# A change to a kernel

A Trainium2 kernel in Tile for eight cores. Each change is traced through the code before it is run; then its result is given, and at the end why.

## The kernel

This version passes the check below.

~~~python
import concourse.bass as bass
import concourse.tile as tile
from concourse import mybir
from concourse.libnrt import PhysicalAddress, get_dma_mask_from_physical, logical_to_physical_core_id
F32, BF16, U32 = mybir.dt.float32, mybir.dt.bfloat16, mybir.dt.uint32
AF, ALU, AX = mybir.ActivationFunctionType, mybir.AluOpType, mybir.AxisListType
POOL = mybir.EngineType.Pool
SHIFT = 30.0
EPS = 1e-5
def input_shard_spec():
    grp = ("core_b", "hbm")
    return {
        "L0_attn_x": ("core_a", grp, None),
        "L0_attn_Wq": (grp, None, None),
        "L0_attn_bq": (grp, None),
        "L0_attn_Wk": (grp, None, None),
        "L0_attn_bk": (grp, None),
        "L0_attn_Wv": (grp, None, None),
        "L0_attn_bv": (grp, None),
    }
def bcast(ap, pos, n):
    a = list(ap.ap)
    a.insert(pos, [0, n])
    return bass.AP(tensor=ap.tensor, offset=ap.offset, ap=a)
def peers(arm):
    base = arm.logical - arm.logical % 8
    out = []
    for r in range(8):
        phys = logical_to_physical_core_id(base + r, arm.node_id_4, trn_type="TRN2")
        out.append((PhysicalAddress.from_phys(phys, node_id=arm.node_id_4), phys))
    return arm.logical % 8, out
def split_engines(mask, taken, n):
    mine = [e for e in range(16) if (mask & ~taken) >> e & 1][:n]
    assert len(mine) == n
    return sum(1 << e for e in mine)
def kernel(tc: tile.TileContext, ins: dict, outs: list) -> None:
    nc = tc.nc
    out = outs[0]
    x = ins["L0_attn_x"]
    with (
        tc.tile_pool(name="const", bufs=1) as cp,
        tc.tile_pool(name="work", bufs=2) as wp,
        tc.tile_pool(name="pt", bufs=4) as ptp,
        tc.tile_pool(name="ps_s", bufs=2, space=bass.MemoryType.PSUM) as ps_s,
        tc.tile_pool(name="ps_a", bufs=1, space=bass.MemoryType.PSUM) as ps_a,
        tc.tile_pool(name="ps_m", bufs=2, space=bass.MemoryType.PSUM) as ps_m,
        tc.tile_pool(name="ps_o", bufs=1, space=bass.MemoryType.PSUM) as ps_o,
    ):
        xT = cp.tile([128, 4, 2, 256], BF16, name="xT")
        y_rx = [cp.tile([128, 256], BF16, name=f"y_rx{c}") for c in range(2)]
        out_rx = cp.tile([128, 8, 2, 256], BF16, name="out_rx")
        nc.gpsimd.memset(out_rx[:].bitcast(U32), 0)
        with tc.collective(
            replica_groups=[list(range(8))],
            shared_outs=[xT[:], y_rx[0][:], y_rx[1][:], out_rx[:]],
            sems=5,
        ) as cc:
            body(tc, nc, cc, ins, out, cp, wp, ptp, ps_s, ps_a, ps_m, ps_o, xT, y_rx, out_rx)
def body(tc, nc, cc, ins, out, cp, wp, ptp, ps_s, ps_a, ps_m, ps_o, xT, y_rx, out_rx):
    s_x, s_y, s_o = cc.sems[0], cc.sems[1:3], cc.sems[3:5]
    x_sb = cp.tile([128, 2, 256], BF16, name="x_sb")
    for t in range(2):
        (nc.sync if t == 0 else nc.scalar).dma_start(out=x_sb[:, t, :], in_=ins["L0_attn_x"][0, t * 128:(t + 1) * 128, :])
    wq = cp.tile([128, 2, 4, 32], BF16, name="wq")
    wk = cp.tile([128, 2, 4, 32], BF16, name="wk")
    wv = cp.tile([128, 2, 4, 16], BF16, name="wv")
    bqk = cp.tile([128, 2], BF16, name="bqk")
    nc.vector.memset(wq[:].bitcast(U32), 0)
    nc.vector.memset(wk[:].bitcast(U32), 0)
    nc.vector.memset(bqk[:], 0.0)
    for k in range(2):
        nc.sync.dma_start(out=wk[:, k, :, 0:16], in_=ins["L0_attn_Wk"][:, k * 128:(k + 1) * 128, :].rearrange("h p d -> p h d"))
        nc.scalar.dma_start(out=wq[:, k, :, 0:16], in_=ins["L0_attn_Wq"][:, k * 128:(k + 1) * 128, :].rearrange("h p d -> p h d"))
    for h in range(4):
        nc.gpsimd.dma_start(out=bqk[32 * h:32 * h + 16, 0:1], in_=ins["L0_attn_bq"][h, :].rearrange("(d one) -> d one", one=1))
        nc.gpsimd.dma_start(out=bqk[32 * h:32 * h + 16, 1:2], in_=ins["L0_attn_bk"][h, :].rearrange("(d one) -> d one", one=1))
    for k in range(2):
        nc.sync.dma_start(out=wv[:, k, :, :], in_=ins["L0_attn_Wv"][:, k * 128:(k + 1) * 128, :].rearrange("h p d -> p h d"))
    wr = cp.tile([128, 2, 8], BF16, name="wr")
    nc.sync.dma_start(out=wr[:], in_=ins["L0_ffn_Wr"][:, :].rearrange("(k p) e -> p k e", p=128))
    bv = cp.tile([128, 64], BF16, name="bv")
    nc.gpsimd.dma_start(out=bv[:], in_=bcast(ins["L0_attn_bv"][:, :].rearrange("h d -> (h d)"), 0, 128))
    bo = cp.tile([128, 256], BF16, name="bo")
    nc.gpsimd.dma_start(out=bo[:], in_=bcast(ins["L0_attn_bo"][:], 0, 128))
    wg, wu, wd = [], [], []
    wo = cp.tile([128, 2, 256], BF16, name="wo")
    for e in range(8):
        for lst, nm in ((wg, "Wg"), (wu, "Wu"), (wd, "Wd")):
            w = cp.tile([128, 2, 256], BF16, name=f"{nm}{e}")
            nc.sync.dma_start(out=w[:], in_=ins[f"L0_ffn_{nm}"][e, :, :].rearrange("(k p) n -> p k n", p=128))
            lst.append(w)
        if e == 2:
            nc.sync.dma_start(out=wo[:], in_=ins["L0_attn_Wo"][:, :].rearrange("(k p) n -> p k n", p=128))
    ident = cp.tile([128, 128], BF16, name="ident")
    nc.vector.memset(ident[:], 1.0)
    nc.gpsimd.affine_select(out=ident[:], in_=ident[:], pattern=[[1, 128]], compare_op=ALU.is_equal, fill=0.0, base=0, channel_multiplier=-1)
    qz = [cp.tile([128, 4, 512], BF16, name=f"qz{c}") for c in range(2)]
    for c in range(2):
        nc.gpsimd.memset(qz[c][:].bitcast(U32), 0)
    vaug = cp.tile([128, 8, 4, 17], BF16, name="vaug")
    nc.gpsimd.memset(vaug[:], 1.0)
    iota8 = cp.tile([128, 8], F32, name="iota8")
    nc.gpsimd.iota(iota8[:], pattern=[[1, 8]], base=0, channel_multiplier=0, allow_small_or_imprecise_dtypes=True)
    nshift = cp.tile([128, 1], F32, name="nshift")
    nc.vector.memset(nshift[:], -SHIFT)
    ones = cp.tile([128, 128], BF16, name="ones")
    nc.vector.memset(ones[:], 1.0)
    xr = cp.tile([128, 2, 256], BF16, name="xr")
    pr = ps_m.tile([128, 2, 256], BF16, tag="m")
    for t in range(2):
        for k in range(2):
            nc.tensor.transpose(pr[:, k, t * 128:(t + 1) * 128], x_sb[:, t, k * 128:(k + 1) * 128], ident[:])
    nc.scalar.copy(xr[:], pr[:])
    stats = cp.tile([128, 2, 6], F32, name="stats")
    mv = cp.tile([128, 2, 2], F32, name="mv")
    rstd = cp.tile([128, 2], F32, name="rstd")
    xn = cp.tile([128, 2, 256], BF16, name="xn")
    for t in range(2):
        nc.vector.bn_stats(stats[:, t, :], x_sb[:, t, :])
        nc.vector.bn_aggr(mv[:, t, :], stats[:, t, :])
    nc.vector.tensor_scalar(out=rstd[:], in0=mv[:, :, 1], scalar1=EPS, scalar2=None, op0=ALU.add)
    nc.scalar.activation(out=rstd[:], in_=rstd[:], func=AF.Sqrt)
    nc.vector.reciprocal(rstd[:], rstd[:])
    for t in range(2):
        nc.vector.tensor_scalar(out=xn[:, t, :], in0=x_sb[:, t, :], scalar1=mv[:, t, 0:1], scalar2=rstd[:, t:t + 1], op0=ALU.subtract, op1=ALU.mult)
    xmine = cp.tile([128, 2, 256], BF16, name="xmine")
    pt = ps_m.tile([128, 2, 256], BF16, tag="m")
    for t in range(2):
        for k in range(2):
            nc.tensor.transpose(pt[:, k, t * 128:(t + 1) * 128], xn[:, t, k * 128:(k + 1) * 128], ident[:])
    nc.vector.tensor_copy(xmine[:], pt[:])
    for arm in tc.SwitchCoreId([POOL], n=256):
        r, pa = peers(arm)
        me = pa[r][1]
        tr, taken = [], 0
        for g in range(4):
            to, phys = pa[r - r % 4 + g]
            m = split_engines(get_dma_mask_from_physical(me, phys), taken, 4)
            taken |= m
            tr.append(bass.RemoteDMATransfer(dma_engine_mask=m, srcs=[xmine[:]], dsts=[bass.Dst(xT[:, r % 4, :, :], rid=to.rid, pnc=to.pnc, write_sem=s_x.sem)]))
        cc.remote_dma_fused(tr)
    cc.wait_inc(s_x, 16, acquire=[xT[:]])
    pl = ps_m.tile([128, 3, 8], F32, tag="m")
    for c in range(2):
        for k in range(2):
            nc.tensor.matmul(pl[:, c, :], lhsT=xr[:, k, c * 128:(c + 1) * 128], rhs=wr[:, k, :], start=(k == 0), stop=(k == 1))
    for k in range(2):
        nc.tensor.matmul(pl[:, 2, :], lhsT=ones[:], rhs=wr[:, k, :], start=(k == 0), stop=(k == 1))
    cs = cp.tile([128, 8], F32, name="cs")
    nc.vector.tensor_copy(cs[:], pl[:, 2, :])
    lg = cp.tile([128, 2, 8], F32, name="lg")
    nmean = cp.tile([128, 2], F32, name="nmean")
    nc.vector.tensor_scalar(out=nmean[:], in0=mv[:, :, 0], scalar1=-1.0, scalar2=None, op0=ALU.mult)
    for c in range(2):
        nc.vector.scalar_tensor_tensor(out=lg[:, c, :], in0=cs[:], scalar=nmean[:, c:c + 1], in1=pl[:, c, :], op0=ALU.mult, op1=ALU.add)
        nc.vector.tensor_scalar(out=lg[:, c, :], in0=lg[:, c, :], scalar1=rstd[:, c:c + 1], scalar2=None, op0=ALU.mult)
    top = cp.tile([128, 2, 8], F32, name="top")
    idx = cp.tile([128, 2, 8], U32, name="idx")
    for c in range(2):
        nc.vector.max_with_indices(out_max=top[:, c, :], out_indices=idx[:, c, :], in_=lg[:, c, :])
    idf = cp.tile([128, 2, 2], F32, name="idf")
    nc.vector.tensor_copy(idf[:], idx[:, :, 0:2])
    wt = cp.tile([128, 2, 2], F32, name="wt")
    nc.vector.tensor_tensor(out=wt[:, :, 1], in0=top[:, :, 1], in1=top[:, :, 0], op=ALU.subtract)
    nc.scalar.activation(out=wt[:, :, 1], in_=wt[:, :, 1], func=AF.Exp)
    den = cp.tile([128, 2], F32, name="den")
    nc.vector.tensor_scalar(out=den[:], in0=wt[:, :, 1], scalar1=1.0, scalar2=2.0, op0=ALU.add, op1=ALU.mult)
    nc.vector.reciprocal(wt[:, :, 0], den[:])
    nc.vector.tensor_tensor(out=wt[:, :, 1], in0=wt[:, :, 1], in1=wt[:, :, 0], op=ALU.mult)
    we = cp.tile([128, 2, 8], F32, name="we")
    we2 = cp.tile([128, 2, 8], F32, name="we2")
    web = cp.tile([128, 2, 8], BF16, name="web")
    for c in range(2):
        nc.vector.tensor_scalar(out=we[:, c, :], in0=iota8[:], scalar1=idf[:, c, 0:1], scalar2=wt[:, c, 0:1], op0=ALU.is_equal, op1=ALU.mult)
        nc.vector.tensor_scalar(out=we2[:, c, :], in0=iota8[:], scalar1=idf[:, c, 1:2], scalar2=wt[:, c, 1:2], op0=ALU.is_equal, op1=ALU.mult)
    nc.vector.tensor_tensor(out=web[:], in0=we[:], in1=we2[:], op=ALU.add)
    wb = cp.tile([128, 8, 256], BF16, name="wb")
    xw = []
    for q in range(4):
        pw = ps_m.tile([128, 2, 256], F32, tag="m")
        for j in range(2):
            for c in range(2):
                nc.tensor.matmul(pw[:, j, c * 128:(c + 1) * 128], lhsT=web[:, c, 2 * q + j:2 * q + j + 1].to_broadcast([128, 128]), rhs=ident[:], start=True, stop=True)
        nc.scalar.copy(wb[:, 2 * q:2 * q + 2, :], pw[:])
        for j in range(2):
            t = cp.tile([128, 2, 256], BF16, name=f"xw{2 * q + j}")
            nc.gpsimd.tensor_tensor(out=t[:], in0=xmine[:], in1=bcast(wb[:, 2 * q + j, :], 1, 2), op=ALU.mult)
            xw.append(t)
    xbo = cp.tile([128, 2, 256], F32, name="xbo")
    nc.gpsimd.tensor_tensor(out=xbo[:], in0=x_sb[:], in1=bcast(bo[:], 1, 2), op=ALU.add)
    bqf = cp.tile([128, 2], F32, name="bqf")
    nc.vector.tensor_copy(bqf[:], bqk[:])
    kT = cp.tile([128, 1024], BF16, name="kT")
    def do_k(j):
        p = ps_m.tile([128, 512], F32, tag="m")
        for k in range(2):
            nc.tensor.matmul(p[:], lhsT=wk[:, k, :, :], rhs=xT[:, 2 * j:2 * j + 2, k, :], start=(k == 0), stop=(k == 1))
        nc.scalar.activation(out=kT[:, j * 512:(j + 1) * 512], in_=p[:], func=AF.Identity, bias=bqf[:, 1:2])
    def do_q(c):
        p = ps_m.tile([128, 512], F32, tag="m")
        for k in range(2):
            nc.tensor.matmul(p[:], lhsT=wq[:, k, :, :], rhs=xT[:, :, k, c * 128:(c + 1) * 128], start=(k == 0), stop=(k == 1))
        for h in range(4):
            sl = slice(32 * h, 32 * h + 32)
            nc.vector.tensor_scalar(out=qz[c][sl, h, :], in0=p[sl, :], scalar1=bqf[sl, 0:1], scalar2=None, op0=ALU.add)
    def do_v():
        p = ps_m.tile([128, 8, 64], F32, tag="m")
        for t in range(8):
            for k in range(2):
                nc.tensor.matmul(p[:, t, :], lhsT=xT[:, t // 2, k, (t % 2) * 128:(t % 2) * 128 + 128], rhs=wv[:, k, :, :], start=(k == 0), stop=(k == 1))
        nc.vector.tensor_tensor(out=vaug[:, :, :, 0:16], in0=p[:].rearrange("p t (h d) -> p t h d", h=4), in1=bcast(bv[:].rearrange("p (h d) -> p h d", h=4), 1, 8), op=ALU.add)
    do_k(0)
    do_q(0)
    do_v()
    do_k(1)
    do_q(1)
    mo = ps_o.tile([128, 2, 256], F32, name="mo")
    state = {"first": True}
    def acc_mo(c, lhsT, rhs):
        nc.tensor.matmul(mo[:, c, :], lhsT=lhsT, rhs=rhs, start=state["first"], stop=True, skip_group_check=True)
        state["first"] = False
    def moe_piece(e, m):
        p = ps_m.tile([128, 2, 256], F32, tag="m")
        for k in range(2):
            nc.tensor.matmul(p[:, 0, :], lhsT=wg[e][:, k, m * 128:(m + 1) * 128], rhs=xmine[:, k, :], start=(k == 0), stop=(k == 1))
        for k in range(2):
            nc.tensor.matmul(p[:, 1, :], lhsT=wu[e][:, k, m * 128:(m + 1) * 128], rhs=xw[e][:, k, :], start=(k == 0), stop=(k == 1))
        th = wp.tile([128, 256], BF16, tag="th")
        nc.scalar.activation(out=th[:], in_=p[:, 0, :], func=AF.Tanh, scale=0.5)
        h = wp.tile([128, 256], F32, tag="h")
        nc.vector.scalar_tensor_tensor(out=h[:], in0=th[:], scalar=1.0, in1=p[:, 0, :], op0=ALU.add, op1=ALU.mult)
        a = wp.tile([128, 256], BF16, tag="a")
        nc.vector.scalar_tensor_tensor(out=a[:], in0=h[:], scalar=14.0, in1=p[:, 1, :], op0=ALU.min, op1=ALU.mult)
        for c in range(2):
            acc_mo(c, a[:, c * 128:(c + 1) * 128], wd[e][:, m, :])
    pieces = [(e, m) for e in range(8) for m in range(2)]
    def attn_steps(c):
        acc = ps_a.tile([128, 4, 68], F32, tag="acc")
        first = True
        for kb in range(7 + c):
            i0 = max(0, (kb - c + 1) // 2)
            n = 4 - i0
            diag = 2 * i0 + c == kb
            hs = 2 if n > 2 else 4
            st = 512 if n > 2 else n * 128
            for h0 in range(0, 4, hs):
                s = ps_s.tile([128, hs, st], F32, tag="s")
                for hh in range(hs):
                    nc.tensor.matmul(s[:, hh, 0:n * 128], lhsT=kT[:, kb * 128:(kb + 1) * 128], rhs=qz[c][:, h0 + hh, i0 * 128:512], start=True, stop=True)
                p = ptp.tile([128, hs, n * 128], BF16, tag="p")
                nc.scalar.activation(out=p[:], in_=s[:, :, 0:n * 128], func=AF.Exp, bias=nshift[:], scale=0.25)
                if diag:
                    nc.gpsimd.affine_select(out=p[:, :, 0:128], in_=p[:, :, 0:128], pattern=[[0, hs], [1, 128]], compare_op=ALU.is_ge, fill=0.0, base=0, channel_multiplier=-1)
                for hh in range(hs):
                    h = h0 + hh
                    for i in range(n):
                        nc.tensor.matmul(acc[:, i0 + i, h * 17:(h + 1) * 17], lhsT=p[:, hh, i * 128:(i + 1) * 128], rhs=vaug[:, kb, h, :], start=first, stop=True, skip_group_check=True)
                        first = False
                yield
        a4 = acc[:].rearrange("p i (h e) -> p (i h) e", e=17)
        rec = wp.tile([128, 16], F32, tag="rec")
        nc.vector.reciprocal(rec[:], a4[:, :, 16])
        y = wp.tile([128, 4, 64], BF16, tag="y")
        nc.vector.tensor_tensor(out=y[:].rearrange("p i (h d) -> p (i h) d", d=16), in0=a4[:, :, 0:16], in1=bcast(rec[:], 2, 16), op=ALU.mult)
        for arm in tc.SwitchCoreId([POOL], n=256):
            r, pa = peers(arm)
            me = pa[r][1]
            g = r % 4
            tr, taken = [], 0
            for i in range(4):
                to, phys = pa[r - g + i]
                m = split_engines(get_dma_mask_from_physical(me, phys), taken, 4)
                taken |= m
                tr.append(bass.RemoteDMATransfer(dma_engine_mask=m, srcs=[y[:, i, :]], dsts=[bass.Dst(y_rx[c][:, 64 * g:64 * g + 64], rid=to.rid, pnc=to.pnc, write_sem=s_y[c].sem)]))
            cc.remote_dma_fused(tr)
        cc.wait_inc(s_y[c], 16, acquire=[y_rx[c][:]])
    ov = out.rearrange("b (g c p) d -> p (b g) c d", g=4, c=2)
    out_sb = cp.tile([128, 2, 256], BF16, name="out_sb")
    def finish(c):
        p = ps_m.tile([128, 2, 128], BF16, tag="m")
        for k in range(2):
            nc.tensor.transpose(p[:, k, :], y_rx[c][:, k * 128:(k + 1) * 128], ident[:])
        yT = wp.tile([128, 2, 128], BF16, tag="yT")
        nc.vector.tensor_copy(yT[:], p[:])
        for k in range(2):
            acc_mo(c, yT[:, k, :], wo[:, k, :])
        nc.vector.tensor_tensor(out=out_sb[:, c, :], in0=mo[:, c, :], in1=xbo[:, c, :], op=ALU.add)
        for arm in tc.SwitchCoreId([POOL], n=256):
            r, pa = peers(arm)
            me = pa[r][1]
            to, phys = pa[0]
            m = split_engines(get_dma_mask_from_physical(me, phys), 0, 8)
            cc.remote_dma_fused([bass.RemoteDMATransfer(dma_engine_mask=m, srcs=[out_sb[:, c, :]], dsts=[bass.Dst(out_rx[:, r, c, :], rid=to.rid, pnc=to.pnc, write_sem=s_o[c].sem)])])
            if r == 0:
                cc.wait_inc(s_o[c], 64, acquire=[out_rx[:]])
        nc.sync.dma_start(out=ov[:, :, c, :], in_=out_rx[:, :, c, :])
    done = 0
    for c in range(2):
        for _ in attn_steps(c):
            for _ in range(1):
                if done < len(pieces):
                    moe_piece(*pieces[done])
                    done += 1
        while c == 0 and done < 11:
            moe_piece(*pieces[done])
            done += 1
    while done < len(pieces):
        moe_piece(*pieces[done])
        done += 1
    for c in range(2):
        finish(c)
~~~

## The check

Each version is built for the chip and then run in the instruction-level simulator with its race detector on. The run must end, and the outputs must be finite and agree with the reference within bounds. A version can fail by a data race, a semaphore race, a deadlock, NaN or inf, wrong values, a read of memory that it has not written, or a refusal by the build. The simulator fills memory that was never written with NaN and refuses most reads of bytes that still belong to an earlier tile. Tile gives a tile its slot at its first write; tiles of one tag take their slots in the order in which the code first writes them, while other ready work may be reordered; a deadlock over slots is found when the kernel is built.

## Change 1, to the kernel above

~~~diff
--- before.py
+++ after.py
@@ -5,7 +5,7 @@
 F32, BF16, U32 = mybir.dt.float32, mybir.dt.bfloat16, mybir.dt.uint32
 AF, ALU, AX = mybir.ActivationFunctionType, mybir.AluOpType, mybir.AxisListType
 POOL = mybir.EngineType.Pool
-SHIFT = 30.0
+SHIFT = 26.0
 EPS = 1e-5
 def input_shard_spec():
     grp = ("core_b", "hbm")
@@ -49,7 +49,8 @@
         xT = cp.tile([128, 4, 2, 256], BF16, name="xT")
         y_rx = [cp.tile([128, 256], BF16, name=f"y_rx{c}") for c in range(2)]
         out_rx = cp.tile([128, 8, 2, 256], BF16, name="out_rx")
-        nc.gpsimd.memset(out_rx[:].bitcast(U32), 0)
+        nc.gpsimd.memset(out_rx[:, 0:4].bitcast(U32), 0)
+        nc.vector.memset(out_rx[:, 4:8].bitcast(U32), 0)
         with tc.collective(
             replica_groups=[list(range(8))],
             shared_outs=[xT[:], y_rx[0][:], y_rx[1][:], out_rx[:]],
@@ -61,59 +62,59 @@
     x_sb = cp.tile([128, 2, 256], BF16, name="x_sb")
     for t in range(2):
         (nc.sync if t == 0 else nc.scalar).dma_start(out=x_sb[:, t, :], in_=ins["L0_attn_x"][0, t * 128:(t + 1) * 128, :])
+    scr = cp.tile([128, 2], F32, name="scr")
+    nc.vector.memset(scr[:], 1.0)
+    nc.scalar.activation(out=scr[:, 0:1], in_=scr[:, 1:2], func=AF.Sqrt)
     wq = cp.tile([128, 2, 4, 32], BF16, name="wq")
     wk = cp.tile([128, 2, 4, 32], BF16, name="wk")
     wv = cp.tile([128, 2, 4, 16], BF16, name="wv")
-    bqk = cp.tile([128, 2], BF16, name="bqk")
+    brow = cp.tile([1, 2, 4, 32], BF16, name="brow")
+    ident = cp.tile([128, 128], BF16, name="ident")
+    nc.vector.memset(ident[:], 1.0)
+    nc.gpsimd.affine_select(out=ident[:], in_=ident[:], pattern=[[1, 128]], compare_op=ALU.is_equal, fill=0.0, base=0, channel_multiplier=-1)
     nc.vector.memset(wq[:].bitcast(U32), 0)
     nc.vector.memset(wk[:].bitcast(U32), 0)
-    nc.vector.memset(bqk[:], 0.0)
+    nc.vector.memset(brow[:].bitcast(U32), 0)
     for k in range(2):
         nc.sync.dma_start(out=wk[:, k, :, 0:16], in_=ins["L0_attn_Wk"][:, k * 128:(k + 1) * 128, :].rearrange("h p d -> p h d"))
         nc.scalar.dma_start(out=wq[:, k, :, 0:16], in_=ins["L0_attn_Wq"][:, k * 128:(k + 1) * 128, :].rearrange("h p d -> p h d"))
-    for h in range(4):
-        nc.gpsimd.dma_start(out=bqk[32 * h:32 * h + 16, 0:1], in_=ins["L0_attn_bq"][h, :].rearrange("(d one) -> d one", one=1))
-        nc.gpsimd.dma_start(out=bqk[32 * h:32 * h + 16, 1:2], in_=ins["L0_attn_bk"][h, :].rearrange("(d one) -> d one", one=1))
+    wr = cp.tile([128, 2, 8], BF16, name="wr")
+    nc.sync.dma_start(out=wr[:], in_=ins["L0_ffn_Wr"][:, :].rearrange("(k p) e -> p k e", p=128))
+    nc.sync.dma_start(out=brow[:, 0, :, 0:16], in_=ins["L0_attn_bq"][:, :].rearrange("(one h) d -> one h d", one=1))
+    nc.sync.dma_start(out=brow[:, 1, :, 0:16], in_=ins["L0_attn_bk"][:, :].rearrange("(one h) d -> one h d", one=1))
     for k in range(2):
         nc.sync.dma_start(out=wv[:, k, :, :], in_=ins["L0_attn_Wv"][:, k * 128:(k + 1) * 128, :].rearrange("h p d -> p h d"))
-    wr = cp.tile([128, 2, 8], BF16, name="wr")
-    nc.sync.dma_start(out=wr[:], in_=ins["L0_ffn_Wr"][:, :].rearrange("(k p) e -> p k e", p=128))
     bv = cp.tile([128, 64], BF16, name="bv")
-    nc.gpsimd.dma_start(out=bv[:], in_=bcast(ins["L0_attn_bv"][:, :].rearrange("h d -> (h d)"), 0, 128))
-    bo = cp.tile([128, 256], BF16, name="bo")
-    nc.gpsimd.dma_start(out=bo[:], in_=bcast(ins["L0_attn_bo"][:], 0, 128))
+    nc.sync.dma_start(out=bv[:], in_=bcast(ins["L0_attn_bv"][:, :].rearrange("h d -> (h d)"), 0, 128))
     wg, wu, wd = [], [], []
     wo = cp.tile([128, 2, 256], BF16, name="wo")
-    for e in range(8):
+    bo = cp.tile([128, 256], BF16, name="bo")
+    for e in range(0, 8, 2):
         for lst, nm in ((wg, "Wg"), (wu, "Wu"), (wd, "Wd")):
-            w = cp.tile([128, 2, 256], BF16, name=f"{nm}{e}")
-            nc.sync.dma_start(out=w[:], in_=ins[f"L0_ffn_{nm}"][e, :, :].rearrange("(k p) n -> p k n", p=128))
-            lst.append(w)
-        if e == 2:
-            nc.sync.dma_start(out=wo[:], in_=ins["L0_attn_Wo"][:, :].rearrange("(k p) n -> p k n", p=128))
-    ident = cp.tile([128, 128], BF16, name="ident")
-    nc.vector.memset(ident[:], 1.0)
-    nc.gpsimd.affine_select(out=ident[:], in_=ident[:], pattern=[[1, 128]], compare_op=ALU.is_equal, fill=0.0, base=0, channel_multiplier=-1)
+            w = cp.tile([128, 2, 2, 256], BF16, name=f"{nm}{e}")
+            for j in range(2):
+                nc.sync.dma_start(out=w[:, j], in_=ins[f"L0_ffn_{nm}"][e + j, :, :].rearrange("(k p) n -> p k n", p=128))
+                lst.append(w[:, j])
+    nc.sync.dma_start(out=bo[:], in_=bcast(ins["L0_attn_bo"][:], 0, 128))
+    nc.sync.dma_start(out=wo[:], in_=ins["L0_attn_Wo"][:, :].rearrange("(k p) n -> p k n", p=128))
     qz = [cp.tile([128, 4, 512], BF16, name=f"qz{c}") for c in range(2)]
     for c in range(2):
         nc.gpsimd.memset(qz[c][:].bitcast(U32), 0)
     vaug = cp.tile([128, 8, 4, 17], BF16, name="vaug")
-    nc.gpsimd.memset(vaug[:], 1.0)
+    nc.vector.memset(vaug[:, :, :, 16:17], 1.0)
     iota8 = cp.tile([128, 8], F32, name="iota8")
-    nc.gpsimd.iota(iota8[:], pattern=[[1, 8]], base=0, channel_multiplier=0, allow_small_or_imprecise_dtypes=True)
+    for e in range(8):
+        nc.vector.memset(iota8[:, e:e + 1], float(e))
     nshift = cp.tile([128, 1], F32, name="nshift")
     nc.vector.memset(nshift[:], -SHIFT)
     ones = cp.tile([128, 128], BF16, name="ones")
     nc.vector.memset(ones[:], 1.0)
-    xr = cp.tile([128, 2, 256], BF16, name="xr")
-    pr = ps_m.tile([128, 2, 256], BF16, tag="m")
-    for t in range(2):
-        for k in range(2):
-            nc.tensor.transpose(pr[:, k, t * 128:(t + 1) * 128], x_sb[:, t, k * 128:(k + 1) * 128], ident[:])
-    nc.scalar.copy(xr[:], pr[:])
+    tri = cp.tile([128, 128], BF16, name="tri")
+    nc.gpsimd.affine_select(out=tri[:], in_=ones[:], pattern=[[1, 128]], compare_op=ALU.is_ge, fill=0.0, base=0, channel_multiplier=-1)
     stats = cp.tile([128, 2, 6], F32, name="stats")
     mv = cp.tile([128, 2, 2], F32, name="mv")
     rstd = cp.tile([128, 2], F32, name="rstd")
+    nmean = cp.tile([128, 2], F32, name="nmean")
     xn = cp.tile([128, 2, 256], BF16, name="xn")
     for t in range(2):
         nc.vector.bn_stats(stats[:, t, :], x_sb[:, t, :])
@@ -123,12 +124,20 @@
     nc.vector.reciprocal(rstd[:], rstd[:])
     for t in range(2):
         nc.vector.tensor_scalar(out=xn[:, t, :], in0=x_sb[:, t, :], scalar1=mv[:, t, 0:1], scalar2=rstd[:, t:t + 1], op0=ALU.subtract, op1=ALU.mult)
+    nc.vector.tensor_scalar(out=nmean[:], in0=mv[:, :, 0], scalar1=-1.0, scalar2=None, op0=ALU.mult)
     xmine = cp.tile([128, 2, 256], BF16, name="xmine")
+    xr = cp.tile([128, 2, 256], BF16, name="xr")
+    pr = ps_m.tile([128, 2, 256], BF16, tag="m")
+    for t in range(2):
+        for k in range(2):
+            nc.tensor.transpose(pr[:, k, t * 128:(t + 1) * 128], x_sb[:, t, k * 128:(k + 1) * 128], ident[:])
     pt = ps_m.tile([128, 2, 256], BF16, tag="m")
     for t in range(2):
         for k in range(2):
             nc.tensor.transpose(pt[:, k, t * 128:(t + 1) * 128], xn[:, t, k * 128:(k + 1) * 128], ident[:])
     nc.vector.tensor_copy(xmine[:], pt[:])
+    nc.scalar.copy(xr[:], pr[:])
+    nc.scalar.activation(out=scr[:, 0:1], in_=scr[:, 1:2], func=AF.Exp)
     for arm in tc.SwitchCoreId([POOL], n=256):
         r, pa = peers(arm)
         me = pa[r][1]
@@ -139,30 +148,33 @@
             taken |= m
             tr.append(bass.RemoteDMATransfer(dma_engine_mask=m, srcs=[xmine[:]], dsts=[bass.Dst(xT[:, r % 4, :, :], rid=to.rid, pnc=to.pnc, write_sem=s_x.sem)]))
         cc.remote_dma_fused(tr)
-    cc.wait_inc(s_x, 16, acquire=[xT[:]])
     pl = ps_m.tile([128, 3, 8], F32, tag="m")
     for c in range(2):
         for k in range(2):
             nc.tensor.matmul(pl[:, c, :], lhsT=xr[:, k, c * 128:(c + 1) * 128], rhs=wr[:, k, :], start=(k == 0), stop=(k == 1))
     for k in range(2):
         nc.tensor.matmul(pl[:, 2, :], lhsT=ones[:], rhs=wr[:, k, :], start=(k == 0), stop=(k == 1))
+    pb = ps_o.tile([128, 2], F32, tag="mo")
+    for j in range(2):
+        nc.tensor.matmul(pb[:, j:j + 1], lhsT=brow[:, j, :, :], rhs=ones[0:1, 0:1], start=True, stop=True)
     cs = cp.tile([128, 8], F32, name="cs")
     nc.vector.tensor_copy(cs[:], pl[:, 2, :])
+    bqf = cp.tile([128, 2], F32, name="bqf")
+    nc.vector.tensor_copy(bqf[:], pb[:])
     lg = cp.tile([128, 2, 8], F32, name="lg")
-    nmean = cp.tile([128, 2], F32, name="nmean")
-    nc.vector.tensor_scalar(out=nmean[:], in0=mv[:, :, 0], scalar1=-1.0, scalar2=None, op0=ALU.mult)
     for c in range(2):
         nc.vector.scalar_tensor_tensor(out=lg[:, c, :], in0=cs[:], scalar=nmean[:, c:c + 1], in1=pl[:, c, :], op0=ALU.mult, op1=ALU.add)
+    for c in range(2):
         nc.vector.tensor_scalar(out=lg[:, c, :], in0=lg[:, c, :], scalar1=rstd[:, c:c + 1], scalar2=None, op0=ALU.mult)
     top = cp.tile([128, 2, 8], F32, name="top")
     idx = cp.tile([128, 2, 8], U32, name="idx")
     for c in range(2):
         nc.vector.max_with_indices(out_max=top[:, c, :], out_indices=idx[:, c, :], in_=lg[:, c, :])
     idf = cp.tile([128, 2, 2], F32, name="idf")
-    nc.vector.tensor_copy(idf[:], idx[:, :, 0:2])
     wt = cp.tile([128, 2, 2], F32, name="wt")
     nc.vector.tensor_tensor(out=wt[:, :, 1], in0=top[:, :, 1], in1=top[:, :, 0], op=ALU.subtract)
     nc.scalar.activation(out=wt[:, :, 1], in_=wt[:, :, 1], func=AF.Exp)
+    nc.vector.tensor_copy(idf[:], idx[:, :, 0:2])
     den = cp.tile([128, 2], F32, name="den")
     nc.vector.tensor_scalar(out=den[:], in0=wt[:, :, 1], scalar1=1.0, scalar2=2.0, op0=ALU.add, op1=ALU.mult)
     nc.vector.reciprocal(wt[:, :, 0], den[:])
@@ -174,52 +186,50 @@
         nc.vector.tensor_scalar(out=we[:, c, :], in0=iota8[:], scalar1=idf[:, c, 0:1], scalar2=wt[:, c, 0:1], op0=ALU.is_equal, op1=ALU.mult)
         nc.vector.tensor_scalar(out=we2[:, c, :], in0=iota8[:], scalar1=idf[:, c, 1:2], scalar2=wt[:, c, 1:2], op0=ALU.is_equal, op1=ALU.mult)
     nc.vector.tensor_tensor(out=web[:], in0=we[:], in1=we2[:], op=ALU.add)
-    wb = cp.tile([128, 8, 256], BF16, name="wb")
-    xw = []
-    for q in range(4):
-        pw = ps_m.tile([128, 2, 256], F32, tag="m")
-        for j in range(2):
-            for c in range(2):
-                nc.tensor.matmul(pw[:, j, c * 128:(c + 1) * 128], lhsT=web[:, c, 2 * q + j:2 * q + j + 1].to_broadcast([128, 128]), rhs=ident[:], start=True, stop=True)
-        nc.scalar.copy(wb[:, 2 * q:2 * q + 2, :], pw[:])
-        for j in range(2):
-            t = cp.tile([128, 2, 256], BF16, name=f"xw{2 * q + j}")
-            nc.gpsimd.tensor_tensor(out=t[:], in0=xmine[:], in1=bcast(wb[:, 2 * q + j, :], 1, 2), op=ALU.mult)
-            xw.append(t)
-    xbo = cp.tile([128, 2, 256], F32, name="xbo")
-    nc.gpsimd.tensor_tensor(out=xbo[:], in0=x_sb[:], in1=bcast(bo[:], 1, 2), op=ALU.add)
-    bqf = cp.tile([128, 2], F32, name="bqf")
-    nc.vector.tensor_copy(bqf[:], bqk[:])
+    cc.wait_inc(s_x, 16, acquire=[xT[:]])
     kT = cp.tile([128, 1024], BF16, name="kT")
-    def do_k(j):
+    def do_k(j, eng):
         p = ps_m.tile([128, 512], F32, tag="m")
         for k in range(2):
             nc.tensor.matmul(p[:], lhsT=wk[:, k, :, :], rhs=xT[:, 2 * j:2 * j + 2, k, :], start=(k == 0), stop=(k == 1))
-        nc.scalar.activation(out=kT[:, j * 512:(j + 1) * 512], in_=p[:], func=AF.Identity, bias=bqf[:, 1:2])
-    def do_q(c):
+        if eng is nc.scalar:
+            nc.scalar.activation(out=kT[:, j * 512:(j + 1) * 512], in_=p[:], func=AF.Identity, bias=bqf[:, 1:2])
+        else:
+            nc.vector.tensor_scalar(out=kT[:, j * 512:(j + 1) * 512], in0=p[:], scalar1=bqf[:, 1:2], scalar2=None, op0=ALU.add)
+    def do_q(c, n_act):
         p = ps_m.tile([128, 512], F32, tag="m")
         for k in range(2):
             nc.tensor.matmul(p[:], lhsT=wq[:, k, :, :], rhs=xT[:, :, k, c * 128:(c + 1) * 128], start=(k == 0), stop=(k == 1))
         for h in range(4):
             sl = slice(32 * h, 32 * h + 32)
-            nc.vector.tensor_scalar(out=qz[c][sl, h, :], in0=p[sl, :], scalar1=bqf[sl, 0:1], scalar2=None, op0=ALU.add)
+            if h >= 4 - n_act:
+                nc.scalar.activation(out=qz[c][sl, h, :], in_=p[sl, :], func=AF.Identity, bias=bqf[sl, 0:1])
+            else:
+                nc.vector.tensor_scalar(out=qz[c][sl, h, :], in0=p[sl, :], scalar1=bqf[sl, 0:1], scalar2=None, op0=ALU.add)
     def do_v():
         p = ps_m.tile([128, 8, 64], F32, tag="m")
         for t in range(8):
             for k in range(2):
                 nc.tensor.matmul(p[:, t, :], lhsT=xT[:, t // 2, k, (t % 2) * 128:(t % 2) * 128 + 128], rhs=wv[:, k, :, :], start=(k == 0), stop=(k == 1))
         nc.vector.tensor_tensor(out=vaug[:, :, :, 0:16], in0=p[:].rearrange("p t (h d) -> p t h d", h=4), in1=bcast(bv[:].rearrange("p (h d) -> p h d", h=4), 1, 8), op=ALU.add)
-    do_k(0)
-    do_q(0)
-    do_v()
-    do_k(1)
-    do_q(1)
-    mo = ps_o.tile([128, 2, 256], F32, name="mo")
+    wb = cp.tile([128, 8, 256], BF16, name="wb")
+    xw = [None] * 8
+    def make_wb(q, eng):
+        pw = ps_m.tile([128, 2, 256], F32, tag="m")
+        for j in range(2):
+            for c in range(2):
+                nc.tensor.matmul(pw[:, j, c * 128:(c + 1) * 128], lhsT=web[:, c, 2 * q + j:2 * q + j + 1].to_broadcast([128, 128]), rhs=ident[:], start=True, stop=True)
+        (nc.scalar.copy if eng is nc.scalar else nc.vector.tensor_copy)(wb[:, 2 * q:2 * q + 2, :], pw[:])
+    def make_xw(e):
+        t = cp.tile([128, 2, 256], BF16, name=f"xw{e}")
+        nc.gpsimd.tensor_tensor(out=t[:], in0=xmine[:], in1=bcast(wb[:, e, :], 1, 2), op=ALU.mult)
+        xw[e] = t
+    mo = ps_o.tile([128, 2, 256], F32, tag="mo")
     state = {"first": True}
     def acc_mo(c, lhsT, rhs):
         nc.tensor.matmul(mo[:, c, :], lhsT=lhsT, rhs=rhs, start=state["first"], stop=True, skip_group_check=True)
         state["first"] = False
-    def moe_piece(e, m):
+    def moe_up(e, m):
         p = ps_m.tile([128, 2, 256], F32, tag="m")
         for k in range(2):
             nc.tensor.matmul(p[:, 0, :], lhsT=wg[e][:, k, m * 128:(m + 1) * 128], rhs=xmine[:, k, :], start=(k == 0), stop=(k == 1))
@@ -231,33 +241,33 @@
         nc.vector.scalar_tensor_tensor(out=h[:], in0=th[:], scalar=1.0, in1=p[:, 0, :], op0=ALU.add, op1=ALU.mult)
         a = wp.tile([128, 256], BF16, tag="a")
         nc.vector.scalar_tensor_tensor(out=a[:], in0=h[:], scalar=14.0, in1=p[:, 1, :], op0=ALU.min, op1=ALU.mult)
+        return a
+    def moe_down(e, m, a):
         for c in range(2):
             acc_mo(c, a[:, c * 128:(c + 1) * 128], wd[e][:, m, :])
-    pieces = [(e, m) for e in range(8) for m in range(2)]
-    def attn_steps(c):
-        acc = ps_a.tile([128, 4, 68], F32, tag="acc")
-        first = True
-        for kb in range(7 + c):
-            i0 = max(0, (kb - c + 1) // 2)
-            n = 4 - i0
-            diag = 2 * i0 + c == kb
-            hs = 2 if n > 2 else 4
-            st = 512 if n > 2 else n * 128
-            for h0 in range(0, 4, hs):
-                s = ps_s.tile([128, hs, st], F32, tag="s")
-                for hh in range(hs):
-                    nc.tensor.matmul(s[:, hh, 0:n * 128], lhsT=kT[:, kb * 128:(kb + 1) * 128], rhs=qz[c][:, h0 + hh, i0 * 128:512], start=True, stop=True)
-                p = ptp.tile([128, hs, n * 128], BF16, tag="p")
-                nc.scalar.activation(out=p[:], in_=s[:, :, 0:n * 128], func=AF.Exp, bias=nshift[:], scale=0.25)
-                if diag:
-                    nc.gpsimd.affine_select(out=p[:, :, 0:128], in_=p[:, :, 0:128], pattern=[[0, hs], [1, 128]], compare_op=ALU.is_ge, fill=0.0, base=0, channel_multiplier=-1)
-                for hh in range(hs):
-                    h = h0 + hh
-                    for i in range(n):
-                        nc.tensor.matmul(acc[:, i0 + i, h * 17:(h + 1) * 17], lhsT=p[:, hh, i * 128:(i + 1) * 128], rhs=vaug[:, kb, h, :], start=first, stop=True, skip_group_check=True)
-                        first = False
-                yield
-        a4 = acc[:].rearrange("p i (h e) -> p (i h) e", e=17)
+    accs = {}
+    def scores(c, kb, h0, hs, i0):
+        n = 4 - i0
+        st = 512 if hs == 2 else n * 128
+        s = ps_s.tile([128, hs, st], F32, tag="s")
+        for hh in range(hs):
+            nc.tensor.matmul(s[:, hh, 0:n * 128], lhsT=kT[:, kb * 128:(kb + 1) * 128], rhs=qz[c][:, h0 + hh, i0 * 128:512], start=True, stop=True)
+        p = ptp.tile([128, hs, n * 128], BF16, tag="p")
+        nc.scalar.activation(out=p[:], in_=s[:, :, 0:n * 128], func=AF.Exp, bias=nshift[:], scale=0.25)
+        if 2 * i0 + c == kb:
+            nc.vector.tensor_tensor(out=p[:, :, 0:128], in0=p[:, :, 0:128], in1=bcast(tri[:], 1, hs), op=ALU.mult)
+        return p
+    def pv(c, kb, h0, hs, i0, p):
+        first = c not in accs
+        if first:
+            accs[c] = ps_a.tile([128, 4, 68], F32, tag="acc", name=f"acc{c}")
+        for hh in range(hs):
+            h = h0 + hh
+            for i in range(4 - i0):
+                nc.tensor.matmul(accs[c][:, i0 + i, h * 17:(h + 1) * 17], lhsT=p[:, hh, i * 128:(i + 1) * 128], rhs=vaug[:, kb, h, :], start=first, stop=True, skip_group_check=True)
+                first = False
+    def send_y(c):
+        a4 = accs[c][:].rearrange("p i (h e) -> p (i h) e", e=17)
         rec = wp.tile([128, 16], F32, tag="rec")
         nc.vector.reciprocal(rec[:], a4[:, :, 16])
         y = wp.tile([128, 4, 64], BF16, tag="y")
@@ -273,10 +283,11 @@
                 taken |= m
                 tr.append(bass.RemoteDMATransfer(dma_engine_mask=m, srcs=[y[:, i, :]], dsts=[bass.Dst(y_rx[c][:, 64 * g:64 * g + 64], rid=to.rid, pnc=to.pnc, write_sem=s_y[c].sem)]))
             cc.remote_dma_fused(tr)
-        cc.wait_inc(s_y[c], 16, acquire=[y_rx[c][:]])
     ov = out.rearrange("b (g c p) d -> p (b g) c d", g=4, c=2)
     out_sb = cp.tile([128, 2, 256], BF16, name="out_sb")
-    def finish(c):
+    xbo = cp.tile([128, 2, 256], F32, name="xbo")
+    def project(c):
+        cc.wait_inc(s_y[c], 16, acquire=[y_rx[c][:]])
         p = ps_m.tile([128, 2, 128], BF16, tag="m")
         for k in range(2):
             nc.tensor.transpose(p[:, k, :], y_rx[c][:, k * 128:(k + 1) * 128], ident[:])
@@ -284,6 +295,7 @@
         nc.vector.tensor_copy(yT[:], p[:])
         for k in range(2):
             acc_mo(c, yT[:, k, :], wo[:, k, :])
+    def finish(c):
         nc.vector.tensor_tensor(out=out_sb[:, c, :], in0=mo[:, c, :], in1=xbo[:, c, :], op=ALU.add)
         for arm in tc.SwitchCoreId([POOL], n=256):
             r, pa = peers(arm)
@@ -294,18 +306,57 @@
             if r == 0:
                 cc.wait_inc(s_o[c], 64, acquire=[out_rx[:]])
         nc.sync.dma_start(out=ov[:, :, c, :], in_=out_rx[:, :, c, :])
-    done = 0
-    for c in range(2):
-        for _ in attn_steps(c):
-            for _ in range(1):
-                if done < len(pieces):
-                    moe_piece(*pieces[done])
-                    done += 1
-        while c == 0 and done < 11:
-            moe_piece(*pieces[done])
-            done += 1
-    while done < len(pieces):
-        moe_piece(*pieces[done])
-        done += 1
-    for c in range(2):
-        finish(c)
+    steps = []
+    for c in range(2):
+        for kb in range(7 + c):
+            i0 = max(0, (kb - c + 1) // 2)
+            hs = 2 if i0 < 2 else 4
+            for h0 in range(0, 4, hs):
+                steps.append((c, kb, h0, hs, i0))
+    last_e = max(i for i, st in enumerate(steps) if st[0] == 0)
+    pieces = [(e, m) for e in range(8) for m in range(2)]
+    todo = list(pieces)
+    pend = []
+    def moe_next():
+        if todo:
+            e, m = todo.pop(0)
+            if m == 0:
+                if e % 2 == 0 and e + 2 < 8:
+                    make_wb(e // 2 + 1, nc.vector)
+                if e + 1 < 8:
+                    make_xw(e + 1)
+            pend.append((e, m, moe_up(e, m)))
+        if len(pend) > 1 or not todo:
+            if pend:
+                moe_down(*pend.pop(0))
+    do_k(0, nc.scalar)
+    do_q(0, 2)
+    make_wb(0, nc.scalar)
+    make_xw(0)
+    live = [scores(*steps[0])]
+    do_v()
+    live.append(scores(*steps[1]))
+    do_k(1, nc.vector)
+    n = len(steps)
+    e_done = False
+    for i, st in enumerate(steps):
+        moe_next()
+        if i == 2:
+            do_q(1, 0)
+        if i == 6:
+            nc.gpsimd.tensor_tensor(out=xbo[:], in0=x_sb[:], in1=bcast(bo[:], 1, 2), op=ALU.add)
+        pv(*st, live[i])
+        if i == last_e:
+            send_y(0)
+        if i + 2 < n:
+            live.append(scores(*steps[i + 2]))
+        if i == last_e + 5:
+            project(0)
+        if not e_done and not todo and not pend and i >= last_e + 5:
+            e_done = True
+            finish(0)
+    send_y(1)
+    if not e_done:
+        finish(0)
+    project(1)
+    finish(1)
~~~

### Trace

1. The diff in order.
   - `SHIFT` goes from 30 to 26.
   - The `out_rx` memset is split over Pool and Vector.
   - `scr` and two dead activations are new.
   - `bqk` becomes `brow` [1,2,4,32], loaded on sync. `bv` and `bo` move to sync.
   - Weight tiles are paired per two experts.
   - `vaug` gets only column 16 memset; `iota8` is built from eight memsets; `tri` is new.
   - `xr`, `pr`, `nmean` and `idf` move. `wait_inc(s_x)` moves after routing.
   - `pb` is new in `ps_o` under tag "mo", shared with `mo`.
   - `do_k`/`do_q` get engine choices; `make_wb`/`make_xw` become lazy.
   - MoE splits into up and down, attention into `scores`/`pv`/`send_y`; the `s_y` wait moves to `project`, and the main loop is rewritten.

2. `out_rx`. Slots 0:4 and 4:8 of dimension 1 cover all eight. Each half is contiguous bf16, so the U32 view has 128 words in its last dimension. Could a peer's write land before the Vector memset? Both memsets precede `tc.collective`, which names `out_rx[:]` in `shared_outs`, the same declaration that covered the Pool memset; Tile tracks writers by tile, whichever engine they use. The halves are disjoint.

3. `scr`. The memset writes both columns; each activation reads column 1 and writes column 0, which nothing reads. Sqrt(1) and Exp(1) are finite.

4. Bias path. `brow` is zeroed first, then two DMAs fill `brow[:, j, :, 0:16]`, shape [1,4,16], from a [4,16] shard viewed as [1,4,16]. The matmul takes `lhsT=brow[:, j, :, :]` (K=1, M=128) and `rhs=ones[0:1, 0:1]`, so `pb[32h+d, j]` equals the bias of head h, with zero for d of 16 and above. That is the old `bqk` layout. The second `start=True` clears bits in the bank; the Trainium skill's PSUM page says only bits are cleared and data stays, so column 0 survives for the `bqf` copy.
   Does moving biases from the gpsimd queue to sync lose a cast? The DMA page ties casts to SWDGE. The sync queue already loads x and the weights into BF16 tiles, and the printed lines give the biases no separate dtype, so no cast is evidenced.

5. Tag "mo", one slot. `pb` is written, read by the `bqf` copy and finished; `mo` is first written in `moe_down`. The copy depends on nothing later, so no slot cycle exists.

6. Operands without full memsets. `vaug`: column 16 is set, and `do_v` writes 0:16 for all eight t and four heads before the first `pv`. `iota8`: columns 0 to 7 receive 0.0 to 7.0. `idf` is copied before `we` uses it; `nmean` is written before `lg`.

7. Weights. For e=0, j=0 and 1 append `w[:, 0]` and `w[:, 1]`, so list index equals expert through 7. Each entry is a [128,2,256] view, and `wg[e][:, k, ...]` indexes it as before. `wo` and `bo` are loaded before their readers in code.

8. Steps by hand. For c=0, kb 0..6 has i0 = 0,1,1,2,2,3,3: six steps with hs=2 and four with hs=4, ten in all, `last_e`=9. For c=1, i0 = 0,0,1,1,2,2,3,3: eight plus four. n=22. `s` is at most [128,2,512] F32, two banks; PSUM is 4+1+2+1 = 8 banks. At hs=2 each head has its own bank; at i0=2 and hs=4 two heads share a bank, but each is one closed matmul, so the later clear harms nothing.

9. Lookahead. `live` holds steps 0 and 1; trip i consumes i and adds i+2, so at most three `p` tiles live against four slots. `scores` for step 10 comes in trip 8, after `do_q(1, 0)` in trip 2. kT's second half exists before the loop. `acc1` is first written by `pv` in trip 10, after `send_y(0)` in trip 9 read `acc0`. `first` is true for exactly one matmul per c.

10. MoE. Trip 0: `make_wb(1)`, `make_xw(1)` and up(0,0); one pending, no down. Trip 1: up, then down of the first. Two `a` tiles live against two slots; the third write follows the first tile's down. Trip 8 (e=4, m=0) makes wb 6,7 and xw5; xw6 follows in trip 10 and xw7 in trip 12, each after its wb pair. Trip 15 empties `todo` and leaves one pending; trip 16 downs it. All sixteen pieces run, and only the first matmul into `mo` has start.

11. Does `finish(0)` read an incomplete `mo`? `project(0)` is in trip 14 and the last down in trip 16, before `finish(0)` in that trip. Afterwards only `project(1)` writes, into `mo[:, 1, :]`. Tile serialises the Vector read against PE in this bank.

12. Slots of tag "m". `pr` and `pt` fill both; each copy follows without needing a third. `pl` is freed by the `lg` operations, and those need only `cs`, `nmean` and `pl`. Later tiles each end in their own evacuation. `project(0)` may stall PE on y0, but trip 9 already sent y0.

13. Cross-core waits. Could core 0's Pool stop on `wait_inc(s_o[0], 64)` while a peer needs its y1? Peers reach their out0 send after y0 alone: `send_y(0)`, `project(0)`, `finish(0)`. None of these needs y1, so the count reaches 64 from eight senders with eight engines each, and core 0 then sends y1. `s_y[c]` gets 4×4=16, `s_x` 16; each semaphore has one wait, and every `y_rx` or `xT` reader follows its acquire.

14. Mask. `tri` is 1 where column minus partition is at least 0, the old predicate. The product turns an infinite masked entry into NaN where the select did not. That needs 0.25·s above roughly 114 under `SHIFT` 26; the chosen shift gives no sign of such scores, and normalisation cancels the shift. `tri`, `ones` and `p` are all bf16 in SBUF from partition 0.

15. Partial-partition accesses in `do_q`: `p[sl, :]`, `bqf[sl, 0:1]` and `qz[c][sl, ...]` start at 32h alike, legal for Scalar and Vector. The earlier full memset of `qz` precedes them and zeros the rest.

16. No fault stands. The riskiest new access is the `finish(0)` read of `mo[:, 0, :]` inside the loop; the condition `not todo and not pend and i >= last_e + 5` closes it at trip 16. Small doubt remains over the multiplied mask and the split initialisation of shared memory. The forecast is that the version passes.

Verdict before the run: it passes the check (chance of passing: 83 in 100).

### Result

The version passed the check.

## Why change 1 passed

A near version failed with a data race:

~~~text
concourse.bass_interp.WorkerRaceCondition: Worker process crashed during simulation: 1 (exit code 1)
Worker 1 raised bass_rust.RaceCondition: Multi-core race on out_rx_118: prior op issued by core 0, current op issued by core 5 (detected on core 0)
WRITE(out_rx_118) without proper synchronization with prior op WRITE(out_rx_118) which is core 0 Pool instruction #10, but this WRITE is only synchronized with core 0 Pool instructions through #4.
Prior Instruction I-541 :  PL Memset wait:S[DMAHOSTGEN0_88]>=16 out=[dt.uint32@out_rx_118_set:[[2048, 128], [1, 2048]]] mode=Const constant=0  update:S[Pool_88]++1 layer=timed_kernel
[cut]
~~~

From that version to this one:

~~~diff
--- before.py
+++ after.py
@@ -50,4 +50,6 @@
         y_rx = [cp.tile([128, 256], BF16, name=f"y_rx{c}") for c in range(2)]
         out_rx = cp.tile([128, 8, 2, 256], BF16, name="out_rx")
+        nc.gpsimd.memset(out_rx[:, 0:4].bitcast(U32), 0)
+        nc.vector.memset(out_rx[:, 4:8].bitcast(U32), 0)
         with tc.collective(
             replica_groups=[list(range(8))],
@@ -186,5 +188,4 @@
     nc.vector.tensor_tensor(out=web[:], in0=we[:], in1=we2[:], op=ALU.add)
     cc.wait_inc(s_x, 16, acquire=[xT[:]])
-    nc.gpsimd.memset(out_rx[:].bitcast(U32), 0)
     kT = cp.tile([128, 1024], BF16, name="kT")
     def do_k(j, eng):
~~~

The place most easily broken is the zeroing of `out_rx`, because peers write into that buffer on core 0. In `finish`, every core sends `out_sb[:, c, :]` to `out_rx[:, r, c, :]` on `pa[0]`. Before that, x and y travel only inside groups of four (`pa[r - r % 4 + g]`, `pa[r - g + i]`). Core 5 therefore receives no data from core 0 that could tell it a later memset has finished.

What keeps the order is position: both memsets, `out_rx[:, 0:4]` on Pool and `out_rx[:, 4:8]` on Vector, stand before `with tc.collective(...)`, whose `shared_outs` lists `out_rx[:]`. The two halves are disjoint and together cover all eight slots.

The near version had one memset after `cc.wait_inc(s_x, 16, acquire=[xT[:]])`. That call executes nothing, and its acquire covers only this core's uses of `xT`. The message names the pair: a Pool memset of 2048 uint32 words per partition, core 0 Pool instruction #10, against a write issued by core 5 that is synchronized only through #4. The synchronized point is likely the collective's entry. The rule that such a write needs synchronization comes from the message; that entry supplies it for earlier memsets, on Vector too, is inferred from the two runs. On a chip, neither version was run.

The trace in hindsight. Step 2 decided it with "Both memsets precede `tc.collective`". Step 16 then ranked the local `mo` read as riskier.

Step 13 is false where it says "the count reaches 64 from eight senders with eight engines each, and core 0 then sends y1": the sum 8×8=64 is right, but `cc.wait_inc` holds no engine by default. Core 0's later accesses to `out_rx`, such as the sync DMA to `ov`, wait; the send of y1 is no such access, so y1 does not depend on that count.

Step 4 rested on input dtypes not printed. For the check's inputs, the pass settles that doubt, the multiplied mask and the split memset.

To carry over. When the initialisation of a buffer that peers write remotely is moved or split over engines, check that every part still stands before the collective that lists it in `shared_outs`. A `cc.wait_inc` on another buffer does not order that initialisation against a peer.
